# Layer 0 edge aggregation (`l0_edges`): edge weights applied to the gathered rows on ScalarE, with a plain one-hot built on VectorE

A Trainium2 kernel in raw Bass, reviewed for correctness before it was run.

## The reference

~~~python
import numpy as np
import jax
import jax.numpy as jnp
def _softmax(x, axis=-1):
    return jax.nn.softmax(x, axis=axis)
def _gelu(x):
    return jax.nn.gelu(x, approximate=True)
def _silu(x):
    return jax.nn.silu(x)
def _sigmoid(x):
    return jax.nn.sigmoid(x)
def _layernorm(x, axis=-1, eps=1e-05):
    m = jnp.mean(x, axis=axis, keepdims=True)
    v = jnp.var(x, axis=axis, keepdims=True)
    return (x - m) / jnp.sqrt(v + eps)
def _scatter_add(tgt, idx, src, axis=0):
    return tgt.at[idx].add(src)
def _segment_sum(src, seg, n):
    return jax.ops.segment_sum(src, seg, n)
kernel_name = 'mk_gnn_preln_d4_gnn_r8_8381df'
def setup_inputs(seed: int=0):
    np.random.seed(seed)
    _w = jnp.asarray
    def _rec_inputs():
        import jax
        import jax.numpy as jnp
        _gk = jax.random.key(seed)
        x = -0.000202 + 1 * jax.random.normal(jax.random.fold_in(_gk, 1), (6250, 128), jnp.float32)
        _s = jax.random.randint(jax.random.fold_in(_gk, 2), (100000,), 0, 6250, jnp.int32)
        _d = jax.random.randint(jax.random.fold_in(_gk, 3), (100000,), 0, 6250, jnp.int32)
        _loop = jnp.arange(6250, dtype=jnp.int32)
        src = jnp.concatenate([_s, _d, _loop])
        dst = jnp.concatenate([_d, _s, _loop])
        _o = jnp.argsort(dst, stable=True)
        src = src[_o]
        dst = dst[_o]
        edge_attr_128 = -8.16379e-05 + 0.999858 * jax.random.normal(jax.random.fold_in(_gk, 11), (206250, 128), jnp.float32)
        return (x, src, dst, edge_attr_128)
    x, src, dst, edge_attr_128 = _rec_inputs()
    def _L0_gnn_setup():
        import jax, jax.numpy as jnp
        import numpy as np
        N_NODES = 6250
        N_EDGES = 100000
        DIM = 128
        key = jax.random.key(seed)
        k1, k2, k3, k4, k5, k6 = jax.random.split(key, 6)
        x = jax.random.normal(k1, (N_NODES, DIM), dtype=jnp.float32)
        edge_index = jax.random.randint(k2, (2, N_EDGES), 0, N_NODES, dtype=jnp.int64)
        W_w = jax.random.normal(k3, (DIM, DIM), dtype=jnp.float32) * (1.0 / np.sqrt(DIM))
        W_b = jax.random.normal(k4, (DIM,), dtype=jnp.float32) * 0.01
        a_w = jax.random.normal(k5, (2 * DIM, 1), dtype=jnp.float32) * (1.0 / np.sqrt(2 * DIM))
        a_b = jax.random.normal(k6, (1,), dtype=jnp.float32) * 0.01
        return {'x': x, 'edge_index': edge_index, 'W_w': W_w, 'W_b': W_b, 'a_w': a_w, 'a_b': a_b}
    _L0_gnn_all = _L0_gnn_setup()
    _L0_gnn_in = {k: v for k, v in _L0_gnn_all.items() if k in ('W_w', 'W_b', 'a_w', 'a_b')}
    del _L0_gnn_all
    def _L1_gnn_setup():
        import jax, jax.numpy as jnp
        import numpy as np
        N = 6250
        E = 100000
        D = 128
        H = 128
        LN_EPS = 1e-05
        def _layer_norm(x, gamma, beta):
            mu = jnp.mean(x, axis=-1, keepdims=True)
            var = jnp.mean(jnp.square(x - mu), axis=-1, keepdims=True)
            return (x - mu) * jax.lax.rsqrt(var + LN_EPS) * gamma + beta
        key = jax.random.key(seed)
        ks = jax.random.split(key, 9)
        s_d = 1.0 / np.sqrt(D)
        s_h = 1.0 / np.sqrt(H)
        return {'node_embeddings': jax.random.normal(ks[0], (N, D), dtype=jnp.float32), 'edge_embeddings': jax.random.normal(ks[1], (E, D), dtype=jnp.float32), 'edge_index_list': jax.random.randint(ks[2], (2, E), 0, N, dtype=jnp.int64), 'ln_gamma': jnp.ones((D,), dtype=jnp.float32), 'ln_beta': jnp.zeros((D,), dtype=jnp.float32), 'phi_w1': jax.random.normal(ks[3], (D, H), dtype=jnp.float32) * s_d, 'phi_b1': jnp.zeros((H,), dtype=jnp.float32), 'phi_w2': jax.random.normal(ks[4], (H, D), dtype=jnp.float32) * s_h, 'phi_b2': jnp.zeros((D,), dtype=jnp.float32), 'theta_w': jax.random.normal(ks[5], (D, D), dtype=jnp.float32) * s_d, 'theta_b': jnp.zeros((D,), dtype=jnp.float32)}
    _L1_gnn_all = _L1_gnn_setup()
    _L1_gnn_in = {k: v for k, v in _L1_gnn_all.items() if k in ('ln_gamma', 'ln_beta', 'phi_w1', 'phi_b1', 'phi_w2', 'phi_b2', 'theta_w', 'theta_b')}
    del _L1_gnn_all
    def _L2_gnn_setup():
        import jax, jax.numpy as jnp
        import numpy as np
        N = 12500
        E = 100000
        D = 128
        OUT = 128
        key = jax.random.key(seed)
        k = jax.random.split(key, 6)
        x = jax.random.normal(k[0], (N, D), dtype=jnp.float32)
        edge_index = jax.random.randint(k[1], (2, E), 0, N, dtype=jnp.int64)
        Wl = jax.random.normal(k[2], (D, OUT), dtype=jnp.float32) / np.sqrt(D)
        bl = jax.random.normal(k[3], (OUT,), dtype=jnp.float32) * 0.01
        Wr = jax.random.normal(k[4], (D, OUT), dtype=jnp.float32) / np.sqrt(D)
        br = jax.random.normal(k[5], (OUT,), dtype=jnp.float32) * 0.01
        return {'x': x, 'edge_index': edge_index, 'Wl': Wl, 'bl': bl, 'Wr': Wr, 'br': br}
    _L2_gnn_all = _L2_gnn_setup()
    _L2_gnn_in = {k: v for k, v in _L2_gnn_all.items() if k in ('Wl', 'bl', 'Wr', 'br')}
    del _L2_gnn_all
    def _L3_gnn_setup():
        import jax, jax.numpy as jnp
        import numpy as np
        N = 6250
        E = 100000
        IN = 128
        OUT = 32
        H = 4
        NEG_SLOPE = 0.2
        key = jax.random.key(seed)
        k1, k2, k3, k4, k5 = jax.random.split(key, 5)
        x = jax.random.normal(k1, (N, IN), dtype=jnp.float32)
        edge_index = jax.random.randint(k2, (2, E), 0, N, dtype=jnp.int32)
        W = jax.random.normal(k3, (H * OUT, IN), dtype=jnp.float32) * (1.0 / np.sqrt(IN))
        att_src = jax.random.normal(k4, (1, H, OUT), dtype=jnp.float32) * (1.0 / np.sqrt(OUT))
        att_dst = jax.random.normal(k5, (1, H, OUT), dtype=jnp.float32) * (1.0 / np.sqrt(OUT))
        bias = jnp.zeros((H * OUT,), dtype=jnp.float32)
        return {'x': x, 'edge_index': edge_index, 'W': W, 'att_src': att_src, 'att_dst': att_dst, 'bias': bias}
    _L3_gnn_all = _L3_gnn_setup()
    _L3_gnn_in = {k: v for k, v in _L3_gnn_all.items() if k in ('W', 'att_src', 'att_dst', 'bias')}
    del _L3_gnn_all
    return {'x': x, 'src': src, 'dst': dst, 'edge_attr_128': edge_attr_128, 'L0_gnn_W_w': _L0_gnn_in['W_w'], 'L0_gnn_W_b': _L0_gnn_in['W_b'], 'L0_gnn_a_w': _L0_gnn_in['a_w'], 'L0_gnn_a_b': _L0_gnn_in['a_b'], 'L1_gnn_ln_gamma': _L1_gnn_in['ln_gamma'], 'L1_gnn_ln_beta': _L1_gnn_in['ln_beta'], 'L1_gnn_phi_w1': _L1_gnn_in['phi_w1'], 'L1_gnn_phi_b1': _L1_gnn_in['phi_b1'], 'L1_gnn_phi_w2': _L1_gnn_in['phi_w2'], 'L1_gnn_phi_b2': _L1_gnn_in['phi_b2'], 'L1_gnn_theta_w': _L1_gnn_in['theta_w'], 'L1_gnn_theta_b': _L1_gnn_in['theta_b'], 'L2_gnn_Wl': _L2_gnn_in['Wl'], 'L2_gnn_bl': _L2_gnn_in['bl'], 'L2_gnn_Wr': _L2_gnn_in['Wr'], 'L2_gnn_br': _L2_gnn_in['br'], 'L3_gnn_W': _L3_gnn_in['W'], 'L3_gnn_att_src': _L3_gnn_in['att_src'], 'L3_gnn_att_dst': _L3_gnn_in['att_dst'], 'L3_gnn_bias': _L3_gnn_in['bias']}
def reference(x, src, dst, edge_attr_128, L0_gnn_W_w, L0_gnn_W_b, L0_gnn_a_w, L0_gnn_a_b, L1_gnn_ln_gamma, L1_gnn_ln_beta, L1_gnn_phi_w1, L1_gnn_phi_b1, L1_gnn_phi_w2, L1_gnn_phi_b2, L1_gnn_theta_w, L1_gnn_theta_b, L2_gnn_Wl, L2_gnn_bl, L2_gnn_Wr, L2_gnn_br, L3_gnn_W, L3_gnn_att_src, L3_gnn_att_dst, L3_gnn_bias):
    import jax
    import jax.numpy as jnp
    def _L0_gnn_ref(x, edge_index, W_w, W_b, a_w, a_b):
        import jax, jax.numpy as jnp
        import numpy as np
        N_NODES = 6250
        N_EDGES = 100000
        DIM = 128
        h = x @ W_w + W_b
        row, col = (edge_index[0], edge_index[1])
        a_src, a_dst = (a_w[:DIM], a_w[DIM:])
        e = h[row] @ a_src + h[col] @ a_dst + a_b
        e = jax.nn.leaky_relu(e, negative_slope=0.01)
        attention = jax.nn.softmax(e, axis=0)
        msg = attention * h[col]
        out = jax.ops.segment_sum(msg, row, num_segments=N_NODES)
        return out
    def _L1_gnn_ref(node_embeddings, edge_embeddings, edge_index_list, ln_gamma, ln_beta, phi_w1, phi_b1, phi_w2, phi_b2, theta_w, theta_b):
        import jax, jax.numpy as jnp
        import numpy as np
        N = 6250
        E = 100000
        D = 128
        H = 128
        LN_EPS = 1e-05
        def _layer_norm(x, gamma, beta):
            mu = jnp.mean(x, axis=-1, keepdims=True)
            var = jnp.mean(jnp.square(x - mu), axis=-1, keepdims=True)
            return (x - mu) * jax.lax.rsqrt(var + LN_EPS) * gamma + beta
        silu = jax.nn.silu
        x = _layer_norm(node_embeddings, ln_gamma, ln_beta)
        center = edge_index_list[0]
        neigh = edge_index_list[1]
        x_c = x[center]
        x_n = x[neigh]
        s = edge_embeddings + x_c + x_n
        h = silu(s) @ phi_w1 + phi_b1
        theta_edge = silu(h) @ phi_w2 + phi_b2
        edge_msg = x_n * theta_edge
        agg = jax.ops.segment_sum(edge_msg, center, num_segments=N)
        out = silu(x + agg) @ theta_w + theta_b
        return out
    def _L2_gnn_ref(x, edge_index, Wl, bl, Wr, br):
        import jax, jax.numpy as jnp
        import numpy as np
        N = 12500
        E = 100000
        D = 128
        OUT = 128
        n = x.shape[0]
        tgt = edge_index[0]
        nbr = edge_index[1]
        agg_sum = jax.ops.segment_sum(x[nbr], tgt, num_segments=n)
        deg = jax.ops.segment_sum(jnp.ones((edge_index.shape[1],), x.dtype), tgt, num_segments=n)
        agg = agg_sum / jnp.maximum(deg, 1.0)[:, None]
        out = jax.nn.relu(x @ Wl + bl + agg @ Wr + br)
        norm = jnp.linalg.norm(out, axis=1, keepdims=True) + 1e-06
        return out / norm
    def _L3_gnn_ref(x, edge_index, W, att_src, att_dst, bias):
        import jax, jax.numpy as jnp
        import numpy as np
        N = 6250
        E = 100000
        IN = 128
        OUT = 32
        H = 4
        NEG_SLOPE = 0.2
        loop = jnp.arange(N, dtype=edge_index.dtype)
        src = jnp.concatenate([edge_index[0], loop])
        dst = jnp.concatenate([edge_index[1], loop])
        h = (x @ W.T).reshape(N, H, OUT)
        a_src = (h * att_src).sum(-1)
        a_dst = (h * att_dst).sum(-1)
        alpha = a_src[src] + a_dst[dst]
        alpha = jax.nn.leaky_relu(alpha, NEG_SLOPE)
        amax = jax.ops.segment_max(alpha, dst, num_segments=N)
        ex = jnp.exp(alpha - amax[dst])
        denom = jax.ops.segment_sum(ex, dst, num_segments=N)
        w = ex / denom[dst]
        msg = h[src] * w[:, :, None]
        out = jax.ops.segment_sum(msg, dst, num_segments=N)
        return out.reshape(N, H * OUT) + bias
    edge_index = jnp.stack([src, dst])
    h = jnp.maximum(_layernorm(x, axis=-1), 0.0)
    x = x + _L0_gnn_ref(h, edge_index, L0_gnn_W_w, L0_gnn_W_b, L0_gnn_a_w, L0_gnn_a_b)
    h = jnp.maximum(_layernorm(x, axis=-1), 0.0)
    x = x + _L1_gnn_ref(h, edge_attr_128, edge_index, L1_gnn_ln_gamma, L1_gnn_ln_beta, L1_gnn_phi_w1, L1_gnn_phi_b1, L1_gnn_phi_w2, L1_gnn_phi_b2, L1_gnn_theta_w, L1_gnn_theta_b)
    h = jnp.maximum(_layernorm(x, axis=-1), 0.0)
    x = x + _L2_gnn_ref(h, edge_index, L2_gnn_Wl, L2_gnn_bl, L2_gnn_Wr, L2_gnn_br)
    h = jnp.maximum(_layernorm(x, axis=-1), 0.0)
    x = x + _L3_gnn_ref(h, edge_index, L3_gnn_W, L3_gnn_att_src, L3_gnn_att_dst, L3_gnn_bias)
    return x
_drawn_inputs = setup_inputs
def setup_inputs(seed=0):
    import zlib
    import numpy as np
    out = dict(_drawn_inputs(seed))
    spreads = {'L1_gnn_ln_gamma': (1.0, 0.2),
     'L1_gnn_ln_beta': (0.0, 0.1),
     'L1_gnn_phi_b1': (0.0, 0.1),
     'L1_gnn_phi_b2': (0.0, 0.1),
     'L1_gnn_theta_b': (0.0, 0.351),
     'L3_gnn_bias': (0.0, 0.354)}
    factors = {'L0_gnn_W_w': 8.0,
     'L0_gnn_W_b': 8.0,
     'L0_gnn_a_w': 8.0,
     'L2_gnn_Wl': 3.646,
     'L2_gnn_bl': 8.0,
     'L2_gnn_Wr': 5.027,
     'L2_gnn_br': 8.0,
     'L3_gnn_att_src': 4.364,
     'L3_gnn_att_dst': 8.0}
    for name, (base, spread) in spreads.items():
        noise = np.random.default_rng([zlib.crc32(name.encode()), seed]).standard_normal(out[name].shape)
        drawn = base * np.exp(spread * noise) if base else spread * noise
        out[name] = jnp.asarray(drawn.astype(out[name].dtype))
    for name, factor in factors.items():
        out[name] = (out[name] * factor).astype(out[name].dtype)
    return out
~~~

## The kernel before

This version passed the check below.

Parts that the change does not touch are left out, as marked.

~~~python
import concourse.bass as bass
from concourse import mybir
from contextlib import ExitStack
F32 = mybir.dt.float32
I32 = mybir.dt.int32
BF16 = mybir.dt.bfloat16
ALU = mybir.AluOpType
ACT = mybir.ActivationFunctionType
AX = mybir.AxisListType
ENG = mybir.EngineType
P = 128
N, E, D = 6250, 206250, 128
HEADS, HEAD_DIM = 4, 32
NB = -(-N // P)
NP = NB * P
LAST = N - (NB - 1) * P
DUMMY = NP - 1
HALF = 16
PAIRS = HALF // 2
ET = 1616
E_LAST = E - (P - 1) * ET
NPAIR = -(-((E + NB * (2 * P - 1)) // (2 * P)) // (2 * PAIRS)) * 2 * PAIRS
NT = 2 * NPAIR
NH = NT // HALF
NTX = NT + 4 * HALF
SLOTS = NT * P
W = 132
ROW = D + W
NPX = NTX // 2
QC = NPX // P
UNUSED = NPX - -(-E // (2 * P))
NFILL = NB + UNUSED
NTR = 2 * (NPAIR + UNUSED + NB)
NBLK = NB + 1
EMPTY_DST = NB * P
FAR = -1.0e6
NEG = -1.0e30
BIG = 2.0 ** 100
FENCE = -2.0 ** 126
BY_PAIR = 2 * P + 1
IG = 16
NMEET = 4896
JR = 40
NJ = JR * P
TPP = NTX // P
XW = D + 2
assert NMEET % (3 * IG) == 0 and NMEET >= NTX + (NB - 1) * NB + (IG - 1) * NB and NJ >= NMEET + 2 * IG and NTX % P == 0 and QC * 2 == TPP
LN_EPS = 1e-5
assert (P * ET - E) <= HALF * P and NH % 2 == 0 and NPX % P == 0 and ET * P >= E + 2 * P
BLOCK_RANGE = "block numbers are clamped to 0..NB-1 where they are made"
# ... lines 51 to 54 left out
class PhaseSemaphores:
    def __init__(self, nc):
        self.nc, self.taken = nc, []
    def __call__(self):
        self.taken.append(self.nc.alloc_semaphore(fresh("sem")))
# ... lines 60 to 81 left out
def gnn_kernel(nc, ins, out):
    es = ExitStack()
    sb = lambda shape, dt=F32: es.enter_context(nc.sbuf_tensor(fresh("buf"), shape, dt))
    dram = lambda name, shape, dt=F32: nc.dram_tensor(name, shape, dt).ap()
# ... lines 86 to 104 left out
    with es:
# ... lines 106 to 119 left out
        with nc.sbuf_tensor([1, NPX], I32) as runs, nc.sbuf_tensor([1, 1], I32) as unsorted:
            with nc.sbuf_tensor([P, 3, ET], I32) as ends:
# ... lines 122 to 124 left out
        with nc.sbuf_tensor([P, NB, W], F32) as agg:
# ... lines 126 to 128 left out
        with nc.sbuf_tensor([P, NB, 3, D], BF16) as tab3, nc.sbuf_tensor([P, NPX], F32) as keep:
            l1_nodes(nc, c, ins, qtab[0:1, :], table1, tab3, keep, loc_by_src)
            l1_edges(nc, c, ins, blk_a, table1, rows, tab3, keep, loc_by_src, running)
        with nc.sbuf_tensor([P, NB, W], F32) as agg:
            c["agg"] = agg
            l1_finish(nc, c, ins, table1, running, last_pairs)
            with nc.sbuf_tensor([P, 2, NJ], BF16) as ends_of, nc.sbuf_tensor([1, NJ], I32) as dst_blk, nc.sbuf_tensor([1, NJ // IG], I32) as src_blk:
                l2_lists(nc, c, qtab, tile_rows, starts, meet_rows, ends_of, dst_blk, src_blk)
                with nc.sbuf_tensor([P, NB, 3, XW], BF16) as parts:
# ... lines 138 to 140 left out
        with nc.sbuf_tensor([P, NB, 2 * HEADS], F32) as seg:
            with nc.sbuf_tensor([P, NTX], F32) as final, nc.sbuf_tensor([P, NPX], F32) as fence, nc.sbuf_tensor([P, NPX, HEADS], F32) as adst:
# ... lines 143 to 147 left out
def constants_phase(nc, ins, c):
    x_sb, ident = c["x"], c["ident"]
    with nc.semaphore() as made, nc.semaphore() as loaded, nc.semaphore() as pool_chain, nc.Block() as block:
# ... lines 151 to 179 left out
def rank_phase(nc, c, ins, ends, blk_a, blk_b, last_pairs, last_pairs_b, runs, unsorted, rows, listed, by_loc, no_by_loc, ordered, qtab):
    es = ExitStack()
    sb = lambda shape, dt=F32: es.enter_context(nc.sbuf_tensor(fresh("buf"), shape, dt))
    sem = PhaseSemaphores(nc)
    es.callback(sem.give_back)
    G, BY_ACT = HALF // 2, NBLK // 2
    ones = c["ones"]
    with es:
# ... lines 188 to 202 left out
        ps = es.enter_context(nc.psum_tensor(fresh("psum"), [P, 3, 512], F32))
        psP = es.enter_context(nc.psum_tensor(fresh("psum"), [P, 4, 512], F32))
        marked, placed, place_zero = (sem() for _ in range(3))
        BANK = ET // 4
# ... lines 207 to 211 left out
        with nc.Block() as block:
# ... lines 213 to 432 left out
            def _(dve):
# ... lines 434 to 449 left out
                def count_sources(n):
                    STEP = 5
# ... lines 452 to 550 left out
def spread_phase(nc, ins, c, negm, blk_b, runs, unsorted, rows, listed, ordered, qtab, lists, loc_rows, fences, a_parts):
    es = ExitStack()
    sb = lambda shape, dt=F32: es.enter_context(nc.sbuf_tensor(fresh("buf"), shape, dt))
# ... lines 554 to 556 left out
    WT, G = D + 2, HALF // 2
    SCORE = D + D + 1
    assert NH % R == 0 and R * HALF <= 2 * NB and G * NB <= 512 and PAIRS == 8
    with es:
# ... lines 561 to 572 left out
        psT = es.enter_context(nc.psum_tensor(fresh("psum"), [P, 2, G * P], BF16))
        psX = es.enter_context(nc.psum_tensor(fresh("psum"), [P, 2, 512], F32))
        psS = es.enter_context(nc.psum_tensor(fresh("psum"), [P, 2, 512], F32))
        psM = es.enter_context(nc.psum_tensor(fresh("psum"), [P, 512], F32))
# ... lines 577 to 583 left out
        PLACE, SCORED = 17, 6
        NI = NH // R
# ... lines 586 to 593 left out
        with nc.Block() as block:
# ... lines 595 to 632 left out
            def _(pool):
                nc.gpsimd.iota(slot[:], [[1, 2]], base=0, channel_multiplier=2, allow_small_or_imprecise_dtypes=True)
                nc.gpsimd.iota(numbers[:], [[P, NB]], base=0, channel_multiplier=0, allow_small_or_imprecise_dtypes=True)
                nc.gpsimd.iota(dump[:], [[1, R * HALF]], base=2 * (NPAIR + UNUSED), channel_multiplier=NTR, allow_small_or_imprecise_dtypes=True).then_inc(consts, 1)
                with pool.Fori(0, NH // R) as i:
                    for h in range(R):
# ... lines 639 to 681 left out
            def _(pe):
# ... lines 683 to 685 left out
                pe.sem_inc(scored, 2)
                pe.wait_ge(numbered, 1)
                with pe.Fori(0, NH // R) as i:
                    for h in range(R):
# ... lines 690 to 703 left out
                        def find(g):
# ... lines 705 to 708 left out
                            last.then_inc(scored, 1)
                        pe.wait_ge(hot, n + 1)
                        pe.wait_ge(dst_kept, 2 * n + 1)
                        turn(0, 0, dst_turned)
# ... lines 713 to 746 left out
            def _(dve):
# ... lines 748 to 766 left out
                def find_places(n, h, i):
# ... lines 768 to 783 left out
                    for w in range(2):
                        last = nc.vector.tensor_tensor(sel[:, b, w], bc(iota[:].unsqueeze(1), [P, PAIRS, P, 2]),
                                                       bc(locs[:, b, w, :].rearrange("p (a t) -> p a t", t=2).unsqueeze(2), [P, PAIRS, P, 2]), ALU.is_equal)
                    last.then_inc(hot, 1)
                    lp.link(nc.vector.tensor_copy(node[:], field(1)))
                    lp.link(nc.vector.tensor_tensor(key[:], node[:], field(2).bitcast(F32), ALU.subtract))
# ... lines 790 to 837 left out
def load_order_by_dst(nc, qtab, lists, idx, loc, final, fence):
    with (nc.sbuf_tensor([P, NPX], I32) as pair_blk, nc.semaphore() as loaded, nc.semaphore() as dve_chain, nc.Block() as block):
# ... lines 840 to 853 left out
KB = 7
assert NB % KB == 0
GB = 4
GROUPS = [(first, min(GB, NB - first)) for first in range(0, NB, GB)]
# ... lines 858 to 880 left out
class NodeProduct:
    def __init__(self, es, nc, sb, sem, terms):
        self.terms = terms
        self.hT = sb([P, 2, terms, GB * P])
        self.psT = es.enter_context(nc.psum_tensor(fresh("psum"), [P, 2, terms, 512], F32))
        self.psO = es.enter_context(nc.psum_tensor(fresh("psum"), [P, 2, 512], F32))
        self.transposed, self.turned, self.produced, self.consumed = (sem() for _ in range(4))
def product_tensor(nc, pe, m, ident, ready, blocks, weights):
    for g in range(len(GROUPS) + 1):
        if g < len(GROUPS):
# ... lines 891 to 921 left out
def l0_nodes(nc, c, ins, a_src, a_parts, ends):
    es = ExitStack()
    sb = lambda shape, dt=F32: es.enter_context(nc.sbuf_tensor(fresh("buf"), shape, dt))
    sem = lambda: es.enter_context(nc.semaphore(fresh("sem")))
# ... lines 926 to 982 left out
                ch.link(nc.vector.tensor_tensor(rest[:], a_src[:], a_parts[:, :, 0:1], ALU.subtract))
                ch.link(nc.vector.tensor_copy(a_parts[:, :, 1:2], rest[:]))
                ch.link(nc.vector.tensor_tensor(rest[:], rest[:], a_parts[:, :, 1:2], ALU.subtract))
                ch.link(nc.vector.tensor_copy(a_parts[:, :, 2:3], rest[:]))
def half_of(i, h, ahead=0, R=2):
    return i * (R * HALF) + (h + ahead) * HALF
def compared(nc, c, oh, locs, count):
    return nc.vector.tensor_tensor(oh, bc(c["iota"][:].unsqueeze(1), [P, count, P]), bc(locs.unsqueeze(2), [P, count, P]), ALU.is_equal)
def onehot(nc, c, oh, tile0):
    for t in range(HALF):
        last = nc.vector.tensor_scalar(oh[:, t, :], c["iota"][:], c["loc"][:, bass.ds(tile0 + t, 1)], None, ALU.is_equal)
    return last
def gather_half(nc, pool, table, stage, rows, sem, used):
    for t in range(HALF):
        nc.gpsimd.indirect_dma_start(rows[:, t, 0:used], None, table, bass.IndirectOffsetOnAxis(ap=stage[:, t:t + 1], axis=0)).then_inc(sem, 16)
def pair_blocks(nc, engine, blk, i, h, ahead=0, R=2):
    return nc.values_load_multi_w_load_instructions(
        blk[0:1, bass.ds(i * (R * PAIRS) + (h + ahead) * PAIRS, PAIRS)], engines=[engine], min_val=0, max_val=NB - 1,
        skip_runtime_bounds_check_because=BLOCK_RANGE)[1]
def sum_pairs(nc, ps, oh, rows, width):
    for q in range(PAIRS):
        for s in range(2):
            last = nc.tensor.matmul(ps[:, q // 3, (q % 3) * W:(q % 3) * W + width], oh[:, 2 * q + s, :], rows[:, 2 * q + s, 0:width],
                                    start=(s == 0), stop=(s == 1))
    return last
def add_pairs(nc, dve, agg, ps, blocks, width, added, i, h, R=2):
    for q in range(PAIRS):
        dve.wait_ge(added, i * (R * PAIRS) + (h * PAIRS + q + 1))
        a = flat(agg[:, bass.ds(blocks[q], 1), 0:width])
        nc.vector.tensor_tensor(a, a, ps[:, q // 3, (q % 3) * W:(q % 3) * W + width], ALU.add).then_inc(added, 1)
def turn_onehot(nc, c, oh, psT, sg):
    for t in range(4):
        last = nc.tensor.transpose(psT[:, sg % 2, t * P:(t + 1) * P], oh[:, 4 * sg + t, :], c["ident"][:])
    return last
def l0_edges(nc, c, blk, negm, stored):
    es = ExitStack()
    sb = lambda shape, dt=F32: es.enter_context(nc.sbuf_tensor(fresh("buf"), shape, dt))
    sem = PhaseSemaphores(nc)
    es.callback(sem.give_back)
    agg, R = c["agg"], 4
    assert NH % R == 0 and NT + R * HALF <= NTX
    with es:
        rows, oh, p = sb([P, R, HALF, W]), sb([P, 2, HALF, P]), sb([P, 2, HALF])
        psA = es.enter_context(nc.psum_tensor(fresh("psum"), [P, 2, 3, 512], F32))
        cleared, saved, weights, weighed, partly, summed, added = (sem() for _ in range(7))
        got = [sem() for _ in range(R)]
        by_tile = stored.rearrange("(p t) c -> p t c", p=P)
        NI = NH // R
        with nc.Block() as block:
            @block.sync
            def _(sp):
                for s in range(R):
                    sp.dma_start(rows[:, s], by_tile[:, s * HALF:(s + 1) * HALF, D:ROW]).then_inc(got[s], 16)
                with sp.Fori(0, NI) as i:
                    for s in range(R):
                        sp.wait_ge(summed, R * i + (s + 1))
                        sp.wait_ge(saved, R * i + (s + 1))
                        sp.dma_start(rows[:, s], by_tile[:, bass.ds(i * (R * HALF) + (s + R) * HALF, HALF), D:ROW]).then_inc(got[s], 16)
                for s in range(R):
                    sp.wait_ge(got[s], 16 * NI + 16)
            @block.scalar
            def _(act):
                with act.Fori(0, NI) as i:
                    for s in range(R):
                        n = R * i + s
                        act.wait_ge(got[s], 16 * i + 16)
                        act.wait_ge(weighed, n + 1)
                        nc.scalar.activation(p[:, s % 2, :], rows[:, s, :, D + 1:D + 2].rearrange("p t o -> p (t o)"), ACT.Exp, bias=negm).then_inc(weights, 1)
                        tiles = bass.ds(i * (R * HALF) + s * HALF, HALF)
                        nc.scalar.copy(c["loc"][:, tiles].unsqueeze(2), rows[:, s, :, W - 2:W - 1])
                        nc.scalar.copy(c["idx"][:, tiles].unsqueeze(2), rows[:, s, :, W - 1:W].bitcast(I32)).then_inc(saved, 1)
            @block.tensor
            def _(pe):
                with pe.Fori(0, NI) as i:
                    for s in range(R):
                        n = R * i + s
                        pe.wait_ge(weighed, n + 3)
                        pe.wait_ge(added, PAIRS * n + 1)
                        for q in range(PAIRS):
                            for k in range(2):
                                t = 2 * q + k
                                last = nc.tensor.matmul(psA[:, s % 2, q // 3, (q % 3) * W:(q % 3) * W + D + 1], oh[:, s % 2, t, :], rows[:, s, t, 0:D + 1],
                                                        start=(k == 0), stop=(k == 1))
                            if q == 2:
                                last.then_inc(partly, 1)
                        last.then_inc(summed, 1)
            @block.vector
            def _(dve):
                def weigh(n, s, i):
                    dve.wait_ge(weights, n + 1)
                    if not isinstance(n, int) or n >= 2:
                        dve.wait_ge(summed, n - 1)
                    for t in range(HALF):
                        last = nc.vector.tensor_scalar(oh[:, s % 2, t, :], c["iota"][:], rows[:, s, t, W - 2:W - 1], p[:, s % 2, t:t + 1], ALU.is_equal, ALU.mult)
                    last.then_inc(weighed, 1)
                def add(n, s, i):
                    blocks = pair_blocks(nc, ENG.DVE, blk, i, s, 0, R)
                    dve.wait_ge(partly, n + 1)
                    for q in range(PAIRS):
                        if q == 3:
                            dve.wait_ge(summed, n + 1)
                        dve.wait_ge(added, PAIRS * n + (PAIRS + q + 1))
                        a = flat(agg[:, bass.ds(blocks[q], 1), 0:D + 1])
                        nc.vector.tensor_tensor(a, a, psA[:, s % 2, q // 3, (q % 3) * W:(q % 3) * W + D + 1], ALU.add).then_inc(added, 1)
                dve.sem_inc(weighed, 2)
                dve.sem_inc(added, PAIRS)
                nc.vector.memset(agg[:], 0.0).then_inc(added, 1)
                weigh(0, 0, 0)
                weigh(1, 1, 0)
                add(0, 0, 0)
                for s in range(1, R):
                    weigh(s + 1, (s + 1) % R, (s + 1) // R)
                    add(s, s, 0)
                with dve.Fori(1, NI - 1) as i:
                    for s in range(R):
                        weigh(R * i + (s + 1), (s + 1) % R, i)
                        add(R * i + s, s, i)
                for s in range(R):
                    n = NH - R + s
                    if n + 1 < NH:
                        weigh(n + 1, (s + 1) % R, NI - 1)
                    add(n, s, NI - 1)
def l0_finish(nc, c):
    agg, x = c["agg"], c["x"]
    es = ExitStack()
    sb = lambda shape, dt=F32: es.enter_context(nc.sbuf_tensor(fresh("buf"), shape, dt))
    sem = lambda: es.enter_context(nc.semaphore(fresh("sem")))
    with es:
        z, zi = sb([P, 1]), sb([P, 1])
        ps = es.enter_context(nc.psum_tensor(fresh("psum"), [P, 512], F32))
        dve_chain, zed, total = sem(), sem(), sem()
        with nc.Block() as block:
            @block.tensor
            def _(pe):
                pe.wait_ge(zed, 1)
                nc.tensor.matmul(ps[:, 0:1], c["ones"][:], z[:], start=True, stop=True).then_inc(total, 1)
            @block.vector
            def _(dve):
                ch = Chain(dve, dve_chain)
                nc.vector.tensor_reduce(z[:], agg[:, :, D:D + 1], AX.XY, ALU.add).then_inc(zed, 1)
                dve.wait_ge(total, 1)
                ch.link(nc.vector.reciprocal(zi[:], ps[:, 0:1]))
                ch.link(nc.vector.scalar_tensor_tensor(x[:], agg[:, :, 0:D], zi[:], x[:], ALU.mult, ALU.add))
def store_phase(nc, x_sb, out):
    with nc.semaphore() as stored, nc.Block() as block:
        @block.sync
        def _(sp):
# ... lines 1130 to 1132 left out
def l1_nodes(nc, c, ins, blk_rows, table1, tab3, keep, loc_by_src):
    es = ExitStack()
    sb = lambda shape, dt=F32: es.enter_context(nc.sbuf_tensor(fresh("buf"), shape, dt))
    sem = lambda: es.enter_context(nc.semaphore(fresh("sem")))
    f = c["tab"][:, :, 0:D]
    pairs_of = lambda g: c["loc"][:, g * 2 * P:(g + 1) * 2 * P].rearrange("p (q s) -> p s q", s=2)
    with es:
        tmp, gb, own, again = sb([P, NB, D]), sb([P, 2, D]), NodeStats(sb, sem), NodeStats(sb, sem)
        pair_blk, loc_row = sb([P, NPX], I32), sb([P, QC, 2, P], BF16)
        psL = es.enter_context(nc.psum_tensor(fresh("psum"), [P, 2, 512], F32))
# ... lines 1143 to 1216 left out
TG = 4
BODY = 8
NG = NT // TG
NI = NG // BODY
PG = TG // 2
PB = BODY * PG
assert NG % BODY == 0 and HALF == 4 * TG
def l1_edges(nc, c, ins, blk, table1, stored, tab3, keep, loc_by_src, running):
    es = ExitStack()
    sb = lambda shape, dt=F32: es.enter_context(nc.sbuf_tensor(fresh("buf"), shape, dt))
# ... lines 1227 to 1229 left out
    G = TG * P
# ... lines 1231 to 1234 left out
    with es:
# ... lines 1236 to 1240 left out
        psS = es.enter_context(nc.psum_tensor(fresh("psum"), [P, 2, 512], F32))
        psH = es.enter_context(nc.psum_tensor(fresh("psum"), [P, 1, 512], F32))
        psT = es.enter_context(nc.psum_tensor(fresh("psum"), [P, 2, 512], F32))
        psA = es.enter_context(nc.psum_tensor(fresh("psum"), [P, 2, 512], F32))
# ... lines 1245 to 1248 left out
        SELF = 6
        S_PS, H_PS, THETA, BIASED, SUMMED, ADDED, HALFWAY, KEEP = SELF - 1, SELF, SELF - 2, SELF - 2, SELF - 1, SELF, SELF - 1, 2
# ... lines 1251 to 1260 left out
        with nc.Block() as block:
            @block.sync
            def _(sp):
                def edges_of(half, h):
                    sp.dma_start(ea[:, 4 * h:4 * h + 4].rearrange("p g t d -> p (g t) d"), by_tile[:, bass.ds(half * HALF, HALF), 0:D]).then_inc(edges_got[h], 16)
                def locs_of(half, h):
                    sp.dma_start(locs[:, h], loc_by_src[bass.ds(half * PAIRS, PAIRS), :].rearrange("(o q) k -> o (q k)", o=1).broadcast_to([P, HALF * P])).then_inc(loc_got[h], 16)
                sp.sem_inc(edges_got[1], 16)
                sp.sem_inc(kept[0], 32)
# ... lines 1270 to 1276 left out
                sp.dma_start(b2[:], row_of(ins["L1_gnn_phi_b2"]).broadcast_to([P, D])).then_inc(loaded, 16)
                sp.wait_ge(cleared, 1)
                sp.dma_start(running[:, NPAIR:NPAIR + 1, :], ring[:, PB - 1:PB, :]).then_inc(blank, 16)
                with sp.Fori(0, NI) as i:
                    for h in range(2):
# ... lines 1282 to 1284 left out
                        edges_of(2 * i + (h + 2), h)
                        sp.wait_ge(added, BODY * i + (4 * h + 4 + ADDED))
                        sp.dma_start(running[:, bass.ds(PB * i + PAIRS * h, PAIRS), :], ring[:, PAIRS * h:PAIRS * h + PAIRS, :]).then_inc(kept[h], 16)
                sp.wait_ge(loaded, 64)
# ... lines 1289 to 1294 left out
            def _(pool):
                def gather(i, j, again):
# ... lines 1297 to 1301 left out
                    for t in range(TG):
                        at = 4 * (j % 4) + t
                        nc.gpsimd.indirect_dma_start(xn[:, j, t, :], None, table1, bass.IndirectOffsetOnAxis(ap=stage[:, j // 4, at:at + 1], axis=0)).then_inc(got[j], 16)
                nc.gpsimd.iota(number[:], [[1, 1]], base=0, channel_multiplier=1, allow_small_or_imprecise_dtypes=True).then_inc(numbered, 1)
                for j in range(BODY):
                    gather(0, j, False)
# ... lines 1308 to 1323 left out
            def _(pe):
# ... lines 1325 to 1329 left out
                def step(i, j):
# ... lines 1331 to 1361 left out
                    if inside(i, j, 0):
                        pe.wait_ge(msg_ready, BODY * i + (j + 1))
                        pe.wait_ge(added, BODY * i + (j - 1 + ADDED))
                        for q in range(PG):
                            for k in range(2):
                                t = 2 * q + k
                                last = nc.tensor.matmul(psA[:, j % 2, q * P:(q + 1) * P], oh[:, j, t * P:(t + 1) * P], msg[:, j % 2, t * P:(t + 1) * P],
                                                        start=(k == 0), stop=(k == 1))
                        last.then_inc(summed, 1)
                pe.sem_inc(s_ps, S_PS)
                pe.sem_inc(h_ps, H_PS)
# ... lines 1373 to 1377 left out
            def _(dve):
                held = {}
                def step(i, j):
# ... lines 1381 to 1389 left out
                    if inside(i, j, 5):
                        if g5 % 4 == 0:
                            dve.wait_ge(loc_staged, at)
                        elif inside(i, j, 0):
                            dve.wait_ge(added, at)
                        col = TG * (g5 % 4)
                        compared(nc, c, oh[:, g5].rearrange("p (t k) -> p t k", t=TG), loc_st[:, g5 // 4, col:col + TG], TG).then_inc(hot, 1)
                    if j % 4 == 3 and inside(i, j, 5):
                        h = g5 // 4
                        dve.wait_ge(loc_got[h], half_at)
                        dve.wait_ge(s_ps, at)
                        nc.vector.tensor_scalar(turned[:, h, :], locs[:, h, :], number[:], None, ALU.is_equal).then_inc(turned_hot, 1)
                    if inside(i, j, 4):
                        if g4 % 4 == 0:
                            dve.wait_ge(edges_got[g4 // 4], half_at)
                        dve.wait_ge(got[g4], rows_at)
                        nc.vector.tensor_tensor(ea[:, g4], ea[:, g4], xn[:, g4], ALU.add).then_inc(partial, 1)
                    if j % 4 == 3 and inside(i, j, 4) and inside(i, j, 9):
# ... lines 1408 to 1422 left out
                    if inside(i, j, 0):
# ... lines 1424 to 1427 left out
                        if not inside(i, j, 5) or g5 % 4 == 0:
                            dve.wait_ge(added, at)
                        dve.wait_ge(summed, at)
                        for q in range(PG):
                            p = PG * j + q
                            if q:
                                dve.wait_ge(halfway, at)
                            nc.vector.scalar_tensor_tensor(ring[:, p, :], ring[:, (p - 1) % PB, :], keep_st[:, h, PG * at_half + q:PG * at_half + q + 1],
                                                           psA[:, j % 2, q * P:(q + 1) * P], ALU.mult, ALU.add).then_inc(added if q else halfway, 1)
                dve.sem_inc(biased, BIASED)
                dve.sem_inc(added, ADDED)
# ... lines 1439 to 1442 left out
                nc.vector.tensor_copy(loc_st[:, 0], c["loc"][:, 0:HALF]).then_inc(loc_staged, 4)
                nc.vector.memset(ring[:, PB - 1, :], 0.0).then_inc(cleared, 1)
                dve.wait_ge(loaded, 64)
                dve.wait_ge(numbered, 1)
                dve.wait_ge(blank, 16)
                over_bodies(dve, step, -5)
def l1_finish(nc, c, ins, table1, running, last_pairs):
    es = ExitStack()
    sb = lambda shape, dt=F32: es.enter_context(nc.sbuf_tensor(fresh("buf"), shape, dt))
# ... lines 1452 to 1454 left out
    with es:
# ... lines 1456 to 1459 left out
        EARLY = 4
# ... lines 1461 to 1467 left out
        with nc.Block() as block:
# ... lines 1469 to 1479 left out
            def _(act):
# ... lines 1481 to 1483 left out
                for g, (first, count) in enumerate(GROUPS):
                    act.wait_ge(summed, g + 1)
                    if g >= 2:
                        act.wait_ge(m.transposed, g - 1)
# ... lines 1488 to 1493 left out
            def _(dve):
# ... lines 1495 to 1497 left out
                for first, count in GROUPS:
                    for chunk in range(first // KB, (first + count - 1) // KB + 1):
                        dve.wait_ge(fetched[chunk], 16 * KB)
                    nc.vector.tensor_tensor(tab[:, first:first + count, 0:D], tab[:, first:first + count, 0:D], agg[:, first:first + count, 0:D], ALU.add).then_inc(summed, 1)
                dve.wait_ge(based, 1)
                product_vector(nc, dve, m, lambda g, first, count, ps: nc.vector.tensor_tensor(
                    x[:, first:first + count, :], x[:, first:first + count, :], ps, ALU.add))
def l2_lists(nc, c, qtab, tile_rows, starts, meet_rows, ends_of, dst_blk, src_blk):
    es = ExitStack()
    sb = lambda shape, dt=F32: es.enter_context(nc.sbuf_tensor(fresh("buf"), shape, dt))
    sem = PhaseSemaphores(nc)
    es.callback(sem.give_back)
    KG = 10
    assert JR % (2 * KG) == 0 and KG % 2 == 0
    with es:
# ... lines 1513 to 1525 left out
        psL = es.enter_context(nc.psum_tensor(fresh("psum"), [P, 2, 512], F32))
        psB = es.enter_context(nc.psum_tensor(fresh("psum"), [P, 512], F32))
# ... lines 1528 to 1532 left out
        with nc.Block() as block:
# ... lines 1534 to 1550 left out
            def _(pool):
# ... lines 1552 to 1566 left out
                for k in range(JR):
                    nc.gpsimd.indirect_dma_start(gath(k).rearrange("p k e -> p (k e)"), None, tile_rows, bass.IndirectOffsetOnAxis(ap=tile_of[:, k:k + 1], axis=0)).then_inc(got[k // KG], 16)
            @block.scalar
            def _(act):
# ... lines 1571 to 1609 left out
            def _(dve):
# ... lines 1611 to 1676 left out
                for g in range(JR // KG):
                    dve.wait_ge(got[g], 16 * KG)
                    part = gath(g * KG, KG)[:, :, 0:P]
                    nc.vector.tensor_tensor(part, part, bc(lift_of[:, g * KG:(g + 1) * KG].unsqueeze(2), [P, KG, P]), ALU.subtract).then_inc(lowered, 1)
def l2_nodes(nc, c, parts):
    es = ExitStack()
    sb = lambda shape, dt=F32: es.enter_context(nc.sbuf_tensor(fresh("buf"), shape, dt))
    sem = lambda: es.enter_context(nc.semaphore(fresh("sem")))
# ... lines 1685 to 1721 left out
def l2_edges(nc, c, ends_of, dst_blk, src_blk, parts):
    es = ExitStack()
    sb = lambda shape, dt=F32: es.enter_context(nc.sbuf_tensor(fresh("buf"), shape, dt))
# ... lines 1725 to 1727 left out
    U, H, R = IG, IG // 2, 3
    with es:
# ... lines 1730 to 1732 left out
        psM = es.enter_context(nc.psum_tensor(fresh("psum"), [P, 2, H, P], F32))
        psO = es.enter_context(nc.psum_tensor(fresh("psum"), [P, R, 512], F32))
        numbered, hot, built, moved, summed, joined, added = (sem() for _ in range(7))
        with nc.Block() as block:
            @block.scalar
            def _(act):
                act.sem_inc(moved, 2)
                with act.Fori(0, NMEET // (R * U)) as i:
                    for h in range(2 * R):
                        g = 2 * R * i + h
                        act.wait_ge(built, g + 1)
                        act.wait_ge(summed, g + 1)
                        nc.scalar.copy(meets[:, h % 2].rearrange("p a k -> p (a k)"), psM[:, h % 2].rearrange("p a k -> p (a k)")).then_inc(moved, 1)
            @block.tensor
            def _(pe):
                def build(g, h, u):
                    if h % 2 == 0:
                        pe.wait_ge(hot, u + 1)
                    pe.wait_ge(moved, g + 1)
                    b = (h // 2) % R
# ... lines 1753 to 1756 left out
                def apply(g, h, u, i):
# ... lines 1758 to 1763 left out
                    for k in range(H):
                        last = nc.tensor.matmul(psO[:, h // 2, 0:3 * XW], meets[:, h % 2, k, :], parts[:, bass.ds(blocks[k], 1), :, :].rearrange("p b w d -> p (b w d)"),
                                                start=(h % 2 == 0 and k == 0), stop=(h % 2 == 1 and k == H - 1))
                    last.then_inc(summed, 1)
                pe.sem_inc(summed, 2)
                build(0, 0, 0)
# ... lines 1770 to 1775 left out
            def _(dve):
                def hot_of(b, at):
                    for to, w in ((hot_dst, 0), (hot_src, 1)):
                        last = nc.vector.tensor_tensor(to[:, b], bc(iota[:].unsqueeze(1), [P, U // 2, P, 2]),
                                                       bc(ends_of[:, w, at].rearrange("p (a t) -> p a t", t=2).unsqueeze(2), [P, U // 2, P, 2]), ALU.is_equal)
                    last.then_inc(hot, 1)
                dve.sem_inc(added, 1)
                dve.sem_inc(joined, R)
                nc.vector.memset(agg[:], 0.0).then_inc(added, 1)
                nc.vector.tensor_copy(iota[:], bc(c["iota"][:].unsqueeze(2), [P, P, 2])).then_inc(numbered, 1)
                dve.wait_ge(numbered, 1)
                hot_of(0, slice(0, U))
                hot_of(1, slice(U, 2 * U))
                with dve.Fori(0, NMEET // (R * U)) as i:
# ... lines 1790 to 1792 left out
                    for h in range(R):
                        u = R * i + h
                        dve.wait_ge(built, 2 * u)
                        hot_of((h + 2) % R, bass.ds(R * U * i + U * (h + 2), U))
                        dve.wait_ge(summed, 2 * u + 4)
                        nc.vector.tensor_reduce(sums[:, h, :], psO[:, h, 0:3 * XW].rearrange("p (w d) -> p d w", w=3), AX.X, ALU.add).then_inc(joined, 1)
                        dve.wait_ge(joined, u + 1 + R)
                        dve.wait_ge(added, u + 2)
                        a = flat(agg[:, bass.ds(blocks[h], 1), 0:D + 1])
                        nc.vector.tensor_tensor(a, a, sums[:, h, 0:D + 1], ALU.add).then_inc(added, 1)
def l2_finish(nc, c, ins):
    es = ExitStack()
    sb = lambda shape, dt=F32: es.enter_context(nc.sbuf_tensor(fresh("buf"), shape, dt))
    sem = lambda: es.enter_context(nc.semaphore(fresh("sem")))
# ... lines 1807 to 1850 left out
SLOPE = 0.2
HW = HEAD_DIM + 1
# ... lines 1853 to 1859 left out
def l3_nodes(nc, c, ins, seg, adst, blk_rows):
    es = ExitStack()
    sb = lambda shape, dt=F32: es.enter_context(nc.sbuf_tensor(fresh("buf"), shape, dt))
    sem = lambda: es.enter_context(nc.semaphore(fresh("sem")))
    tab = c["tab"]
    with es:
        tmp, st, m, hs = sb([P, NB, D]), NodeStats(sb, sem), NodeProduct(es, nc, sb, sem, 1), sb([P, 2, GB, D])
        w, wT, att, low = sb([D, D]), sb([D, D]), sb([P, 2, D]), sb([1, W])
        psW = es.enter_context(nc.psum_tensor(fresh("psum"), [P, 512], F32))
        psD = es.enter_context(nc.psum_tensor(fresh("psum"), [P, 2, 512], F32))
# ... lines 1870 to 1872 left out
        NC_ = NPX // 2
        with nc.Block() as block:
# ... lines 1875 to 1886 left out
            def _(pool):
                nc.gpsimd.iota(number[:], [[1, 1]], base=0, channel_multiplier=1, allow_small_or_imprecise_dtypes=True).then_inc(numbered, 1)
                pool.wait_ge(numbered, 1)
                pool.wait_ge(blocks_in, 16)
                nc.gpsimd.tensor_copy(is_block[:], of_block[:]).then_inc(numbered, 1)
                pool.wait_ge(numbered, 2)
                nc.gpsimd.tensor_scalar(is_block[:], is_block[:], number[:], None, ALU.is_equal).then_inc(matched, 1)
            @block.scalar
            def _(act):
# ... lines 1896 to 1951 left out
WR = W + HEADS
def l3_edges(nc, c, adst, final, fence, loc_rows, fences, running3):
    es = ExitStack()
    sb = lambda shape, dt=F32: es.enter_context(nc.sbuf_tensor(fresh("buf"), shape, dt))
    sem = PhaseSemaphores(nc)
    es.callback(sem.give_back)
    S, R = 2 * HEADS, 4
    K = PAIRS * HEADS
    SEL = HEADS + 1
    assert NH % R == 0 and (NH + R) * PAIRS <= NPX
    with es:
# ... lines 1963 to 1970 left out
        psA = es.enter_context(nc.psum_tensor(fresh("psum"), [P, 3, 512], F32))
        psE_ = es.enter_context(nc.psum_tensor(fresh("psum"), [P, 512], F32))
        psS_ = es.enter_context(nc.psum_tensor(fresh("psum"), [P, 512], F32))
        psP = es.enter_context(nc.psum_tensor(fresh("psum"), [P, 512], F32))
        psB = es.enter_context(nc.psum_tensor(fresh("psum"), [P, 512], F32))
        psV = es.enter_context(nc.psum_tensor(fresh("psum"), [P, 512], F32))
# ... lines 1977 to 1986 left out
        C = 3
# ... lines 1988 to 2002 left out
        with nc.Block() as block:
            @block.sync
            def _(sp):
                def loc_of(half, s):
                    sp.dma_start(locs[:, s % 2], loc_rows[bass.ds(half * PAIRS, PAIRS), :].rearrange("(o q) k -> o (q k)", o=1).broadcast_to([P, HALF * P])).then_inc(loc_got[s], 16)
                def marks_of(half, s):
                    sp.dma_start(marks[:, s], fences[bass.ds(half * PAIRS, PAIRS), :].unsqueeze(1).broadcast_to([PAIRS, HEADS, BY_PAIR])).then_inc(mark_got[s], 16)
# ... lines 2010 to 2017 left out
                for s in range(2):
                    loc_of(s, s)
                sp.wait_ge(cleared, 1)
                sp.dma_start(running3[:, NPAIR:NPAIR + 1, :], ring[:, 2 * PAIRS - 1:2 * PAIRS, :]).then_inc(blank, 16)
                sp.wait_ge(blank, 16)
                sp.sem_inc(blanked, 1)
                with sp.Fori(0, NH // R) as i:
                    for h in range(R):
# ... lines 2026 to 2028 left out
                        marks_of(R * i + (h + R), h)
                        sp.wait_ge(added[PAIRS - 1], R * i + (h + 1 + C))
                        sp.dma_start(running3[:, bass.ds(R * PAIRS * i + PAIRS * h, PAIRS), :], ring[:, PAIRS * (h % 2):PAIRS * (h % 2) + PAIRS, :]).then_inc(kept[h], 16)
                for s in range(R):
# ... lines 2033 to 2036 left out
            def _(pool):
                nc.gpsimd.iota(number[:], [[1, 1]], base=0, channel_multiplier=1, allow_small_or_imprecise_dtypes=True).then_inc(numbered, 1)
                for h in range(R):
                    pool.wait_ge(staged, h + 1)
                    pool.sem_inc(gathering, 1)
                    gather_half(nc, pool, c["table"], stage[:, h], rows[:, h], got[h], W)
                with pool.Fori(1, NH // R) as i:
                    for h in range(R):
                        pool.wait_ge(staged, R * i + (h + 1))
                        pool.wait_ge(summed[2], R * i + (h + 1 - R + C - 1))
                        pool.sem_inc(gathering, 1)
                        gather_half(nc, pool, c["table"], stage[:, h], rows[:, h], got[h], W)
            @block.scalar
            def _(act):
                def step(i, h):
                    at = at_half(act, i, h)
                    if inside(i, h, 0):
                        act.wait_ge(zed, at)
                        act.wait_ge(added[PAIRS - 1], at)
                        nc.scalar.activation(share.rearrange("p t h o -> p t (h o)"), z[:], ACT.Exp).then_inc(weights, 1)
                        nc.scalar.activation(scores_of(rows[:, h]), z[:], ACT.Exp).then_inc(columns, 1)
# ... lines 2058 to 2229 left out
def l3_finish(nc, c, ins, seg, running3, last_pairs):
    x, tab = c["x"], c["tab"]
    es = ExitStack()
    sb = lambda shape, dt=F32: es.enter_context(nc.sbuf_tensor(fresh("buf"), shape, dt))
    sem = lambda: es.enter_context(nc.semaphore(fresh("sem")))
    with es:
# ... lines 2236 to 2239 left out
        EARLY = 4 * KB
# ... lines 2241 to 2284 left out
_INS = ["x", "src", "dst", "edge_attr_128", "L0_gnn_W_w", "L0_gnn_W_b", "L0_gnn_a_w", "L0_gnn_a_b", "L1_gnn_ln_gamma",
# ... lines 2286 to 2288 left out
def kernel(**inputs):
# ... lines 2290 to 2294 left out
    for name in _INS:
        a = np.ascontiguousarray(inputs[name])
        arrays[f"in_{name}"] = a
        aps[name] = nc.dram_tensor(f"in_{name}", a.shape, mybir.dt.from_np(a.dtype), kind="ExternalInput").ap()
    out = nc.dram_tensor("out_x", (N, D), F32, kind="ExternalOutput").ap()
# ... lines 2300 to 2303 left out
~~~

## The change

The 16 fused compare-and-multiply instructions that VectorE issued per half are replaced by one broadcast compare over bf16 `iota` and `locs`, which writes an unweighted one-hot in pair layout `[PAIRS, P, 2]`. The softmax weight `p` now goes onto the rows: ScalarE scales `rows[:, s, t, 0:D + 1]` in place after its `Exp`. VectorE then no longer waits for the exponentials and picks the local indices straight from the loaded rows, so the two engines prepare a half in parallel. The matmul consumes scaled rows and the plain one-hot and sums the same products.

~~~diff
--- before.py
+++ after.py
@@ -1021,11 +1021,12 @@
     es.callback(sem.give_back)
     agg, R = c["agg"], 4
     assert NH % R == 0 and NT + R * HALF <= NTX
     with es:
-        rows, oh, p = sb([P, R, HALF, W]), sb([P, 2, HALF, P]), sb([P, 2, HALF])
+        rows, oh, p = sb([P, R, HALF, W]), sb([P, 2, PAIRS, P, 2]), sb([P, 2, HALF])
+        iota, locs = sb([P, P, 2], BF16), sb([P, 2, HALF], BF16)
         psA = es.enter_context(nc.psum_tensor(fresh("psum"), [P, 2, 3, 512], F32))
-        cleared, saved, weights, weighed, partly, summed, added = (sem() for _ in range(7))
+        cleared, numbered, saved, weights, weighed, picked, hot, partly, summed, added = (sem() for _ in range(10))
         got = [sem() for _ in range(R)]
         by_tile = stored.rearrange("(p t) c -> p t c", p=P)
         NI = NH // R
         with nc.Block() as block:
@@ -1045,37 +1046,42 @@
                 with act.Fori(0, NI) as i:
                     for s in range(R):
                         n = R * i + s
                         act.wait_ge(got[s], 16 * i + 16)
-                        act.wait_ge(weighed, n + 1)
                         nc.scalar.activation(p[:, s % 2, :], rows[:, s, :, D + 1:D + 2].rearrange("p t o -> p (t o)"), ACT.Exp, bias=negm).then_inc(weights, 1)
                         tiles = bass.ds(i * (R * HALF) + s * HALF, HALF)
                         nc.scalar.copy(c["loc"][:, tiles].unsqueeze(2), rows[:, s, :, W - 2:W - 1])
                         nc.scalar.copy(c["idx"][:, tiles].unsqueeze(2), rows[:, s, :, W - 1:W].bitcast(I32)).then_inc(saved, 1)
+                        act.wait_ge(weights, n + 1)
+                        for t in range(HALF):
+                            last = nc.scalar.activation(rows[:, s, t, 0:D + 1], rows[:, s, t, 0:D + 1], ACT.Copy, scale=p[:, s % 2, t:t + 1])
+                        last.then_inc(weighed, 1)
             @block.tensor
             def _(pe):
                 with pe.Fori(0, NI) as i:
                     for s in range(R):
                         n = R * i + s
-                        pe.wait_ge(weighed, n + 3)
+                        pe.wait_ge(weighed, n + 1)
+                        pe.wait_ge(hot, n + 1)
                         pe.wait_ge(added, PAIRS * n + 1)
                         for q in range(PAIRS):
                             for k in range(2):
                                 t = 2 * q + k
-                                last = nc.tensor.matmul(psA[:, s % 2, q // 3, (q % 3) * W:(q % 3) * W + D + 1], oh[:, s % 2, t, :], rows[:, s, t, 0:D + 1],
+                                last = nc.tensor.matmul(psA[:, s % 2, q // 3, (q % 3) * W:(q % 3) * W + D + 1], oh[:, s % 2, q, :, k], rows[:, s, t, 0:D + 1],
                                                         start=(k == 0), stop=(k == 1))
                             if q == 2:
                                 last.then_inc(partly, 1)
                         last.then_inc(summed, 1)
             @block.vector
             def _(dve):
                 def weigh(n, s, i):
-                    dve.wait_ge(weights, n + 1)
+                    dve.wait_ge(got[s], 16 * i + 16)
+                    nc.vector.tensor_copy(locs[:, s % 2, :].unsqueeze(2), rows[:, s, :, W - 2:W - 1]).then_inc(picked, 1)
                     if not isinstance(n, int) or n >= 2:
                         dve.wait_ge(summed, n - 1)
-                    for t in range(HALF):
-                        last = nc.vector.tensor_scalar(oh[:, s % 2, t, :], c["iota"][:], rows[:, s, t, W - 2:W - 1], p[:, s % 2, t:t + 1], ALU.is_equal, ALU.mult)
-                    last.then_inc(weighed, 1)
+                    dve.wait_ge(picked, n + 1)
+                    nc.vector.tensor_tensor(oh[:, s % 2], bc(iota[:].unsqueeze(1), [P, PAIRS, P, 2]),
+                                            bc(locs[:, s % 2, :].rearrange("p (a t) -> p a t", t=2).unsqueeze(2), [P, PAIRS, P, 2]), ALU.is_equal).then_inc(hot, 1)
                 def add(n, s, i):
                     blocks = pair_blocks(nc, ENG.DVE, blk, i, s, 0, R)
                     dve.wait_ge(partly, n + 1)
                     for q in range(PAIRS):
@@ -1083,9 +1089,10 @@
                             dve.wait_ge(summed, n + 1)
                         dve.wait_ge(added, PAIRS * n + (PAIRS + q + 1))
                         a = flat(agg[:, bass.ds(blocks[q], 1), 0:D + 1])
                         nc.vector.tensor_tensor(a, a, psA[:, s % 2, q // 3, (q % 3) * W:(q % 3) * W + D + 1], ALU.add).then_inc(added, 1)
-                dve.sem_inc(weighed, 2)
+                nc.vector.tensor_copy(iota[:], bc(c["iota"][:].unsqueeze(2), [P, P, 2])).then_inc(numbered, 1)
+                dve.wait_ge(numbered, 1)
                 dve.sem_inc(added, PAIRS)
                 nc.vector.memset(agg[:], 0.0).then_inc(added, 1)
                 weigh(0, 0, 0)
                 weigh(1, 1, 0)
~~~

## The check

The check is the build for the chip, then a run in the instruction-level simulator with its race detector on. The run must end, and the outputs must be finite and agree with the reference within bounds. The ways it can end:

A. it passes
B. a data race: two accesses to the same memory (SBUF, PSUM or DRAM) that nothing orders, a PSUM bank conflict among them
C. a semaphore race: a wait that different increments can meet, or an increment or clear that is not ordered with a wait and can change what the wait sees
D. deadlock or hang: instructions wait on each other for ever, whether the build finds the cycle, the simulator stops, or the run times out
E. NaN or inf turns up in an output or on the way
F. wrong values: finite, but they differ from the reference by more than the check allows
G. a read of memory that was never written or still holds another tile's data, or an access out of bounds
H. the build refuses the kernel: no space, an operand or instruction that the hardware rules do not allow, or a check of the builder such as low-precision accumulation
I. the chip stops the program with an error

## The review, before the run

Sizes: NPAIR = 864, NT = 1728, NH = 108, R = 4, NI = 27. The VectorE loop `dve.Fori(1, NI - 1)` therefore runs i = 1..25.

**`rows[:, s]`, DMA write against VectorE read (least trust).** `weigh` used to wait on `weights`, counted by the half number `n`. ScalarE increments `weights` only after its own `got[s]` wait, so the load was ordered transitively. Now `weigh` waits directly with `dve.wait_ge(got[s], 16 * i + 16)`, so its third argument matters for the first time.
- Prologue: `weigh(s + 1, (s + 1) % R, (s + 1) // R)` gives trip 1 for half 4, which is right.
- Loop: `weigh(R * i + (s + 1), (s + 1) % R, i)`. At s = 3 this prepares half 4(i+1) in slot 0, which belongs to trip i+1, but it passes `i`.
- At i = 1 it prepares half 8. Slot 0 has had the loads for halves 0, 4 and 8, so the load of half 8 brings `got[0]` to 48. The wait asks only for 32, which the load of half 4 already gave.
- Tail: s = 0..2 pass NI-1 with slots 1..3, which is right; s = 3 is skipped.

Another edge could still cover it. SP issues the load of half 8 after `summed` ≥ 5 and `saved` ≥ 5. Before `weigh(8, 0, 1)`, VectorE has seen `summed` ≥ 7 from `add(6, ...)`. That shows slot 0 was released, not that the new load landed. `summed` ≥ 7 rests on `weighed` and `hot` up to 7, so on halves 0..6. The only waiter on `got[0]` ≥ 48 is ScalarE at half 8, and VectorE no longer waits on anything from it there. The `summed` wait inside `weigh` comes after the copy and asks only for n - 1 = 7.

So the `tensor_copy` reading `rows[:, 0, :, W - 2:W - 1]` is unordered with the DMA writing the same bytes, on all 25 trips. The load is about 1 MB, a few microseconds, and two halves of work lie between. The values may well come out right, but a detector that follows orderings should report it.

**`rows`, ScalarE in-place scaling.** It writes columns 0..128. `Exp` reads 129, `saved` copies read 130 and 131, and VectorE reads 130, so no bytes overlap. PE waits `weighed` ≥ n + 1. The reload waits `summed`, which implies `weighed`, `hot` and through it `picked`. Safe.

**`p`.** Written and read by ScalarE only, with `act.wait_ge(weights, n + 1)` between. Reuse after two halves is covered by the previous half's `weights` wait and in-order completion. Safe.

**`oh`.** The write waits `summed` ≥ n - 1, so half n - 2 is consumed. PE waits `hot` ≥ n + 1. Safe.

**`locs`.** `picked` orders copy before compare. Reuse follows `add(n - 2)`, whose `summed` wait implies `hot` ≥ n - 1. Safe.

**`psA` and `added`.** Unchanged; eight seeds plus the memset still match.

**Counts.** `weighed` loses its seed of 2 and PE's threshold drops from n + 3 to n + 1. `weights`, `saved`, `weighed`, `picked` and `hot` each rise once per half. No cyclic wait found.

**Shapes and dtypes.** The broadcast compare matches forms already in `spread_phase` and `l2_edges`. `oh[:, s % 2, q, :, k]` is a step-2 fp32 stationary operand with t = 2q + k. Indices 0..127 are exact in bf16. Extra SBUF is 576 bytes per partition. A pointer `scale` on an ACTIVATE is supported (the Trainium skill, "ScalarE: Activation LUTs").

**Numerics.** Column D is scaled too, so the denominator remains the sum of weights. Products are the same up to rounding.

Chances: A 4%, B 85%, C 5%, D 1%, E 1%, F 2%, G 1%, H 1%, I 0%.

Forecast: B

## The result

The version failed with a data race.

~~~text
RaceCondition: Single-core race (core 0)
READ(buf_190) without proper synchronization with prior op WRITE(buf_190) that updates sem_206 to 48, but this READ only waited on sem_206 >= 32 since its last clear or decrement (948 increments before that are not counted). The prior op is SDMA packets on HWDGE queue of SP (qSPDynamicHW) engines 0,1,2,3,4,5,6,7,8,9,10,11,12,13,14,15 (#1907 on engine 0).
Prior Instruction I-6332 :  SP DMACopy out=[dt.float32@buf_190_set:[[8448, 128], [132, 16], [1, 132]], R64[SP_bcreg0_lo:SP_bcreg0_hi]] in=[dt.float32@edge_rows_by_src_set:R[SP_tmp_6330][[521560, 128], [260, 16], [1, 132]], R64[SP_bcreg0_lo:SP_bcreg0_hi]] queue=qSPDynamicHW mode=Copy oob_is_err=True cce_op=AluOpType.bypass single_packet=False ant_dge_precooked=True  update:S[sem_206]+=16
Current Instruction I-7345 : DVE TensorCopy wait:S[sem_206]>=R[DVE_tmp_6996] out=[dt.bfloat16@buf_194_set:[[32, 128], [1, 16]]] in=[dt.float32@buf_190_set+130:[[8448, 128], [132, 16]]]  update:S[sem_201]++1
~~~

## The repair

A later version passed the same check. Against the failing version:

~~~diff
--- before.py
+++ after.py
@@ -1096,19 +1096,19 @@
                 nc.vector.memset(agg[:], 0.0).then_inc(added, 1)
                 weigh(0, 0, 0)
                 weigh(1, 1, 0)
                 add(0, 0, 0)
                 for s in range(1, R):
                     weigh(s + 1, (s + 1) % R, (s + 1) // R)
                     add(s, s, 0)
                 with dve.Fori(1, NI - 1) as i:
                     for s in range(R):
-                        weigh(R * i + (s + 1), (s + 1) % R, i)
+                        weigh(R * i + (s + 1), (s + 1) % R, i + (s + 1) // R)
                         add(R * i + s, s, i)
                 for s in range(R):
                     n = NH - R + s
                     if n + 1 < NH:
                         weigh(n + 1, (s + 1) % R, NI - 1)
                     add(n, s, NI - 1)
 def l0_finish(nc, c):
     agg, x = c["agg"], c["x"]
     es = ExitStack()
~~~

## Why

**The fault.** The change made `weigh` wait on the load itself:

`dve.wait_ge(got[s], 16 * i + 16)`

The threshold is computed from the third argument. In the loop the call is `weigh(R * i + (s + 1), (s + 1) % R, i)`. With R = 4, the call at s = 3 prepares half 4(i + 1) in slot 0. That half belongs to trip i + 1, but the call passes `i`, so the wait is one load short.

The old body of `weigh` did not use `i`. It waited on `weights` with the half number `n`, and ScalarE raised `weights` only after its own `got[s]` wait. The same call line was therefore harmless before the change.

**The arithmetic.** Slot 0 is loaded once before SP's loop and once per SP trip, and each load adds 16 to `got[0]`:
- half 0 brings it to 16,
- half 4 (SP trip 0) brings it to 32,
- half 8 (SP trip 1) brings it to 48.

VectorE's loop starts at i = 1. Its call at s = 3 prepares half 8 and waits for 16 * 1 + 16 = 32, which the load of half 4 already gave. The next instruction copies `rows[:, 0, :, W - 2:W - 1]` while half 8's load may still be writing it, or may not have been issued.

Nothing else orders the two. Before this call, `add(6, 2, 1)` has waited for `summed` ≥ 7, which proves work through half 6 only. `dve.wait_ge(summed, n - 1)` in `weigh` comes after the copy and asks for 7 again.

**The message fits.** The write updates `sem_206` to 48, and the read waited only for 32. The read is a VectorE `TensorCopy` from `buf_190_set+130` with 16 elements at step 132. Offset 130 is W - 2 of slot 0. It writes 16 bf16 values per partition at the start of `buf_194_set`, which is `locs[:, 0]`, and increments `sem_201`, which is `picked`. The write is SP's load of 16 rows of 132 per partition from `edge_rows_by_src`.

By the same count each of trips 1 to 25 has the fault at s = 3. The report names one pair of accesses and shows nothing of the other trips.

**The repair.** It changes one call to `weigh(R * i + (s + 1), (s + 1) % R, i + (s + 1) // R)`. For s = 0..2 the added term is 0. For s = 3 it is 1, so half 8 waits for 48. On the last trip, i = 25, half 104 waits for 16 * 26 + 16 = 432, and SP's trip 25 brings `got[0]` to exactly 432.

This is a cure: the wait now requires the load whose bytes are read. It adds no cycle, since SP issues that load after `summed` and `saved` reach 4 * i + 1, which do not depend on this `weigh`.

The prologue already wrote `(s + 1) // R`. The tail passes `NI - 1` for slots 1 to 3 and skips its last call. Neither needed a change. The scaling on ScalarE, the pair-layout one-hot, `picked`, `hot` and the new `weighed` counts stand untouched in the version that passed.

**Not settled.** No run shows whether the copy really took old values, or how large the output error would have been.

## On a chip

By the code, harm is possible: if the copy ran before the load landed, `locs` could hold indices of the slot's earlier half while the matmul used the new half's rows, and sums could go to wrong nodes with no error. The Trainium skill, "DMA: Bandwidth & Descriptors", says only the full completion increment means the data has landed, and the failing wait did not require this load's increment at all. How often the load would be late on a chip is not shown.

## The review in hindsight

The review named the fault and its letter. The deciding step was to notice that `weigh`'s third argument "matters for the first time" and then to evaluate it separately in the prologue, the loop and the tail. Its figures, 48 needed and 32 awaited at i = 1, are the ones in the tool's message.

It then looked for another edge that might cover the read and closed that too: `summed` ≥ 7 "shows slot 0 was released, not that the new load landed". Without this step the low threshold would have been only a suspicion.

The places it called safe, among them `rows` scaled in place, `oh`, `locs` and the counts, were left unchanged in the version that passed. No flaw that bears on the forecast is seen. Its "only waiter on `got[0]` ≥ 48" leaves out VectorE's own wait for 48 at `weigh(12, 0, 2)`, which comes a trip too late to cover this read.

## What to carry to other kernels

When a wait moves from a derived semaphore to the load's own one, recompute its threshold at every call site, because an argument that was idle before may now set it. In a software pipeline that prepares the next step, check the call where the slot index wraps: its trip number must advance with the slot. A semaphore that proves a slot was released does not prove that the next load into it has landed.
